# A change to a kernel

A Trainium2 kernel in Tile for eight cores. Each change is traced through the code before it is run; then its result is given, and at the end why.

## The inputs

From the reference program:

~~~python
kernel_name = 'mk_rec_standalone_d1_rec_r8_2bf238'
_drawn_inputs = setup_float32
def setup_float32(seed: int=0):
    np.random.seed(seed)
    _w = jnp.asarray
    def _rec_inputs():
        import jax
        import jax.numpy as jnp
        _rk = jax.random.key(0)
        r_behavior_emb = -0.000161372 + 0.999968 * jax.random.normal(jax.random.fold_in(_rk, 1), (512, 200, 128), jnp.float32)
        r_candidate_emb = 0.00222621 + 0.99962 * jax.random.normal(jax.random.fold_in(_rk, 2), (512, 128), jnp.float32)
        return (r_behavior_emb, r_candidate_emb)
    r_behavior_emb, r_candidate_emb = _rec_inputs()
    def _L0_rec_setup():
        import jax, jax.numpy as jnp
        import numpy as np
        B, S, E = (512, 200, 128)
        ATT_H, MLP_H = (128, 256)
        def _glorot(key, shape):
            fan_in, fan_out = (shape[0], shape[1])
            lim = np.sqrt(6.0 / (fan_in + fan_out)).astype(np.float32)
            return jax.random.uniform(key, shape, jnp.float32, -lim, lim)
        key = jax.random.key(0)
        ks = jax.random.split(key, 10)
        return {'behavior_emb': jax.random.normal(ks[0], (B, S, E), jnp.float32), 'candidate_emb': jax.random.normal(ks[1], (B, E), jnp.float32), 'fc1_w': _glorot(ks[2], (2 * E, ATT_H)), 'fc1_b': jnp.zeros((ATT_H,), jnp.float32), 'fc2_w': _glorot(ks[3], (ATT_H, 1)), 'fc2_b': jnp.zeros((1,), jnp.float32), 'mlp1_w': _glorot(ks[4], (2 * E, MLP_H)), 'mlp1_b': jnp.zeros((MLP_H,), jnp.float32), 'mlp2_w': _glorot(ks[5], (MLP_H, 1)), 'mlp2_b': jnp.zeros((1,), jnp.float32)}
    _L0_rec_all = _L0_rec_setup()
    _L0_rec_in = {k: v for k, v in _L0_rec_all.items() if k in ('fc1_w', 'fc1_b', 'fc2_w', 'fc2_b', 'mlp1_w', 'mlp1_b', 'mlp2_w', 'mlp2_b')}
    del _L0_rec_all
    return {'r_behavior_emb': r_behavior_emb, 'r_candidate_emb': r_candidate_emb, 'L0_rec_fc1_w': _L0_rec_in['fc1_w'], 'L0_rec_fc1_b': _L0_rec_in['fc1_b'], 'L0_rec_fc2_w': _L0_rec_in['fc2_w'], 'L0_rec_fc2_b': _L0_rec_in['fc2_b'], 'L0_rec_mlp1_w': _L0_rec_in['mlp1_w'], 'L0_rec_mlp1_b': _L0_rec_in['mlp1_b'], 'L0_rec_mlp2_w': _L0_rec_in['mlp2_w'], 'L0_rec_mlp2_b': _L0_rec_in['mlp2_b']}
def setup_float32(seed=0):
    import zlib
    import numpy as np
    out = dict(_drawn_inputs(seed))
    spreads = {'L0_rec_fc1_b': (0.0, 0.8), 'L0_rec_mlp1_b': (0.0, 0.1)}
    factors = {}
    for name, (base, spread) in spreads.items():
        noise = np.random.default_rng([zlib.crc32(name.encode()), seed]).standard_normal(out[name].shape)
        drawn = base * np.exp(spread * noise) if base else spread * noise
        out[name] = jnp.asarray(drawn.astype(out[name].dtype))
    for name, factor in factors.items():
        out[name] = (out[name] * factor).astype(out[name].dtype)
    return out
def setup_inputs():
    return {k: jnp.asarray(v).astype(jnp.bfloat16) for k, v in setup_float32(0).items()}
~~~

## The kernel

This version passes the check below.

~~~python
import concourse.bass as bass
from concourse import mybir
F32 = mybir.dt.float32
BF16 = mybir.dt.bfloat16
ALU = mybir.AluOpType
ACTF = mybir.ActivationFunctionType
AX = mybir.AxisListType
ET = mybir.EngineType
NG = 4
NC_ = 25
NCP = 26
SPLITS = [[4, 4, 5, 6, 6], [7, 6, 6, 6], [7, 6, 6, 6], [8, 8, 6, 3]]
LOADS = [[4, 4, 5, 6, 6], [7, 6, 6, 6], [7, 6, 12], [13, 12]]
def input_shard_spec():
    ax = ("core_a", "core_b", "hbm")
    return {"r_behavior_emb": (ax, None, None), "r_candidate_emb": (ax, None)}
def kernel(tc, ins, outs):
    nc = tc.nc
    x = ins["r_behavior_emb"]
    cand = ins["r_candidate_emb"]
    fc1w, fc1b = ins["L0_rec_fc1_w"], ins["L0_rec_fc1_b"]
    fc2w = ins["L0_rec_fc2_w"]
    m1w, m1b = ins["L0_rec_mlp1_w"], ins["L0_rec_mlp1_b"]
    m2w, m2b = ins["L0_rec_mlp2_w"], ins["L0_rec_mlp2_b"]
    out = outs[0]
    xg = x[:, :, :].flatten().rearrange("(g p c e) -> g p c e", g=NG, p=128, c=NC_)
    sbs = []
    for g in range(NG):
        c0 = 0
        for n in SPLITS[g]:
            sbs.append((g, c0, n))
            c0 += n
    NS = len(sbs)
    with (
        tc.sbuf_pool(name="const", bufs=1) as cp,
        tc.sbuf_pool(name="xt", bufs=3) as xtp,
        tc.sbuf_pool(name="hr", bufs=4) as hrp,
        tc.sbuf_pool(name="sm", bufs=2) as smp,
        tc.psum_pool(name="pxt", bufs=2) as pxt,
        tc.psum_pool(name="ph", bufs=2) as php,
        tc.psum_pool(name="ps", bufs=1) as psp,
        tc.psum_pool(name="pu", bufs=1) as pup,
        tc.manual_schedule(engines={ET.PE, ET.DVE, ET.Activation, ET.SP, ET.Pool}),
    ):
        xs = [cp.tile([128, NC_, 128], BF16, name=f"x{g}") for g in range(NG)]
        cnd = cp.tile([64, 128], BF16, name="cnd")
        wfc1 = cp.tile([128, 2, 128], BF16, name="wfc1")
        b1 = cp.tile([128, 1], BF16, name="b1")
        w2 = cp.tile([128, 1], BF16, name="w2")
        mb1 = cp.tile([1, 256], BF16, name="mb1")
        mw2 = cp.tile([128, 2], BF16, name="mw2")
        mb2 = cp.tile([1, 1], BF16, name="mb2")
        wm1 = cp.tile([128, 2, 256], BF16, name="wm1")
        loads = []
        for g in range(NG):
            c0 = 0
            for n in LOADS[g]:
                loads.append((g, c0, n))
                c0 += n
        nc.scalar.dma_start(out=wfc1[:], in_=fc1w[:, :].rearrange("(t e) h -> e t h", t=2))
        for g, c0, n in loads:
            nc.sync.dma_start(out=xs[g][:, c0:c0 + n, :], in_=xg[g, :, c0:c0 + n, :])
        ones = cp.tile([128, 128], BF16, name="ones")
        ident = cp.tile([128, 128], BF16, name="ident")
        maskx = cp.tile([128, 16, NCP], BF16, name="maskx")
        nc.vector.memset(ones[:], 1.0)
        nc.vector.memset(ident[:], 0.0)
        nc.vector.memset(maskx[:], 1.0)
        t1 = [cp.tile([128, 32], F32, name=f"t1_{k}") for k in range(2)]
        Es = [cp.tile([128, NCP], BF16, name=f"E{k}") for k in range(2)]
        for k in range(2):
            nc.vector.memset(t1[k][:], 0.0)
            nc.vector.memset(Es[k][:], 0.0)
        nc.gpsimd.affine_select(out=ident[:], in_=ident[:], pattern=[[-1, 128]], base=0, channel_multiplier=1,
                                compare_op=ALU.not_equal, fill=1.0)
        nc.gpsimd.dma_start(out=cnd[:], in_=cand[:, :])
        nc.gpsimd.dma_start(out=b1[:], in_=fc1b[:].rearrange("(p o) -> p o", o=1))
        nc.gpsimd.dma_start(out=w2[:], in_=fc2w[:, :])
        nc.gpsimd.affine_select(out=maskx[:], in_=maskx[:], pattern=[[-8, 16], [0, NCP]], base=0, channel_multiplier=1,
                                compare_op=ALU.is_ge, fill=0.0)
        nc.gpsimd.affine_select(out=maskx[:], in_=maskx[:], pattern=[[8, 16], [0, NCP]], base=7, channel_multiplier=-1,
                                compare_op=ALU.is_ge, fill=0.0)
        nc.gpsimd.dma_start(out=wm1[:], in_=m1w[:, :].rearrange("(t e) h -> e t h", t=2))
        nc.gpsimd.dma_start(out=mb1[:], in_=m1b[:].rearrange("(o f) -> o f", o=1))
        nc.gpsimd.dma_start(out=mw2[:], in_=m2w[:, :].rearrange("(t p) o -> p (t o)", p=128), allow_slow_non_contiguous=True)
        nc.gpsimd.dma_start(out=mb2[:], in_=m2b[:].rearrange("(p o) -> p o", o=1))
        U = pup.tile([128, 2, 64], F32, name="U")
        warm = psp.tile([128, 512], F32, name="S")
        def warm_up(n):
            wmov = ones[:].rearrange("p (o f) -> p o f", o=1).broadcast_to([128, n, 128])
            nc.tensor.matmul(warm[:, :128 * n].rearrange("p (o f) -> p o f", o=n), ones[:], wmov, start=True, stop=True)
        for n in (4, 4, 4, 4, 2):
            warm_up(n)
        candT = cp.tile([128, 64], BF16, name="candT")
        negc = cp.tile([128, 64], F32, name="negc")
        XT, HR, SP = {}, {}, {}
        def st_T(k):
            g, c0, n = sbs[k]
            pt = pxt.tile([128, 8, 128], BF16, name="pxt")
            for j in range(n):
                nc.tensor.transpose(pt[:, j, :], xs[g][:, c0 + j, :], ident[:])
            xt = xtp.tile([128, 8, 128], BF16, name="xt")
            nc.scalar.copy(xt[:, :n, :].rearrange("p c r -> p (c r)").bitcast(F32),
                           pt[:, :n, :].rearrange("p c r -> p (c r)").bitcast(F32))
            XT[k] = xt
        PH = {}
        def st_F(k):
            g, c0, n = sbs[k]
            ph = php.tile([128, 8, 128], F32, name="ph")
            for j in range(0, n, 4):
                m = min(4, n - j)
                nc.tensor.matmul(ph[:, j:j + m, :], wfc1[:, 0, :], XT[k][:, j:j + m, :], start=True, stop=True)
            PH[k] = ph
        def st_H(k):
            g, c0, n = sbs[k]
            hr = hrp.tile([128, 8, 128], BF16, name="hr")
            nb = negc[:, 16 * g:16 * g + 16].rearrange("p (o b q) -> p o b q", o=1, q=1).broadcast_to([128, n, 16, 8])
            nc.vector.tensor_tensor(hr[:, :n, :].rearrange("p c (b q) -> p c b q", q=8),
                                    PH[k][:, :n, :].rearrange("p c (b q) -> p c b q", q=8), nb, ALU.max)
            HR[k] = hr
        def st_S(k):
            g, c0, n = sbs[k]
            if c0 == 0:
                SP[g] = psp.tile([128, 512], F32, name="S")
            for j in range(n):
                nc.tensor.matmul(SP[g][:, c0 + j:c0 + j + 1], HR[k][:, j, :], w2[:], start=(c0 + j == 0),
                                 stop=(c0 + j == NC_ - 1), skip_group_check=True)
            if c0 + n == NC_ and g < NG - 1:
                ssb = smp.tile([128, NC_], F32, name="ssb")
                nc.scalar.copy(ssb[:], SP[g][:, :NC_])
                SP[g] = ssb
        NM, R, MQ, M4, RF, A_ = {}, {}, {}, {}, {}, {}
        def sm_0(g):
            nc.vector.tensor_reduce(t1[g % 2][:, 0:1], SP[g][:, :NC_], AX.X, ALU.max, negate=True)
        def sm_1(g):
            MQ[g] = smp.tile([128, 32], F32, name="t2")
            nc.vector.transpose(MQ[g][:], t1[g % 2][:])
        def sm_2(g):
            M4[g] = smp.tile([128, 4], F32, name="m4")
            nc.vector.tensor_reduce(M4[g][:], MQ[g][:].rearrange("p (b q) -> p b q", q=8), AX.X, ALU.min)
        def sm_3(g):
            NM[g] = smp.tile([128, 32], F32, name="t4")
            nc.vector.transpose(NM[g][:], M4[g][:].rearrange("p (b q) -> p b q", q=1).broadcast_to([128, 4, 8]))
        def sm_e(g):
            r = smp.tile([128, 1], F32, name="r")
            nc.scalar.activation(Es[g % 2][:, :NC_], SP[g][:, :NC_], ACTF.Exp, bias=NM[g][:, 0:1], accum_out=r[:])
            R[g] = r
        un = cp.tile([128, 64], BF16, name="un")
        def ws(g):
            last = g == NG - 1
            RF[g] = cp.tile([128, 16], BF16, name=f"rf{g}")
            A = A_[g] = cp.tile([128, 16, NCP], BF16, name=f"A{g}")
            eb = Es[g % 2][:].rearrange("p (o c) -> p o c", o=1).broadcast_to([128, 16, NCP])
            if last:
                for a, b in ((0, 12), (12, NCP)):
                    nc.vector.tensor_tensor(A[:, :, a:b], eb[:, :, a:b], maskx[:, :, a:b], ALU.mult)
                nc.scalar.activation(RF[g][:], maskx[:, :, 0], ACTF.Copy, scale=R[g][:])
            else:
                nc.gpsimd.tensor_tensor(A[:], eb, maskx[:], ALU.mult)
                nc.gpsimd.tensor_scalar(RF[g][:], maskx[:, :, 0], R[g][:], None, ALU.mult)
        UL = {}
        def ws_pe(g, a, b):
            if g < NG - 1:
                u = U[:, 0, 16 * g:16 * g + 16]
            else:
                if g not in UL:
                    UL[g] = pxt.tile([128, 16], F32, name="pxt")
                u = UL[g][:]
            for c in range(a, b):
                nc.tensor.matmul(u, xs[g][:, c, :], A_[g][:, :, c], start=(c == 0), stop=(c == NC_ - 1))
        def ws_den(g):
            sv = U[:, 1, 16 * g:16 * g + 16] if g < NG - 1 else SP[g][:, 32:48]
            nc.tensor.matmul(sv, ones[:], RF[g][:], start=True, stop=True, skip_group_check=True)
            return sv
        st_T(0)
        st_T(1)
        pcT = psp.tile([128, 64], BF16, name="S")
        nc.tensor.transpose(pcT[:], cnd[:], ident[:64, :64])
        nc.vector.tensor_copy(candT[:], pcT[:])
        st_F(0)
        pcc = psp.tile([128, 64], F32, name="S")
        nc.tensor.matmul(pcc[:], wfc1[:, 1, :], candT[:], start=True, stop=True)
        nc.vector.tensor_scalar(negc[:], pcc[:], b1[:], -1.0, ALU.add, ALU.mult)
        st_H(0)
        SM = [sm_0, sm_1, sm_2, sm_3]
        stage = {}
        ends = {}
        acc = -1
        for g in range(NG):
            acc += len(SPLITS[g])
            ends[acc] = g
        for k in range(2, NS + 1):
            if k < NS:
                st_T(k)
            st_F(k - 1)
            for g in list(stage):
                for _ in range(2 if g == NG - 2 else 1):
                    s = stage[g]
                    if s < 4:
                        SM[s](g)
                    if s == 3:
                        sm_e(g)
                        ws(g)
                    stage[g] = s + 1
            st_H(k - 1)
            if k >= 3:
                st_S(k - 3)
            if stage.get(0) == 6:
                ws_pe(0, 0, 13)
            if stage.get(0) == 7:
                ws_pe(0, 13, NC_)
                ws_den(0)
            if ends.get(k - 3, NG - 1) < NG - 1:
                stage[ends[k - 3]] = 0
        assert stage[NG - 2] == 4
        one = ones[0:1, 0:64]
        st_S(NS - 2)
        st_S(NS - 1)
        g = NG - 1
        pz = [php.tile([128, 64], F32, name="ph") for t in range(2)]
        for t in range(2):
            nc.tensor.matmul(pz[t][:], wm1[:, 1, 128 * t:128 * t + 128], candT[:], start=True, stop=False)
            nc.tensor.matmul(pz[t][:], mb1[:, 128 * t:128 * t + 128], one, start=False, stop=False)
        pl = pxt.tile([1, 64], F32, name="pxt")
        nc.tensor.matmul(pl[:], mb2[:], one, start=True, stop=False)
        for q in range(1, g):
            ws_pe(q, 0, NC_)
            ws_den(q)
        for f in SM:
            f(g)
        sm_e(g)
        ws(g)
        rc = smp.tile([128, 64], F32, name="rc")
        nc.vector.reciprocal(rc[:, 0:48], U[:, 1, 0:48])
        nc.vector.tensor_tensor(un[:, 0:48], U[:, 0, 0:48], rc[:, 0:48], ALU.mult)
        ws_pe(g, 0, 12)
        sv3 = ws_den(g)
        ws_pe(g, 12, NC_)
        nc.vector.reciprocal(rc[:, 48:64], sv3)
        nc.vector.tensor_tensor(un[:, 48:64], UL[g][:], rc[:, 48:64], ALU.mult)
        z = [smp.tile([128, 64], BF16, name=f"z{t}") for t in range(2)]
        for t in range(2):
            nc.tensor.matmul(pz[t][:], wm1[:, 0, 128 * t:128 * t + 128], un[:], start=False, stop=True)
        nc.scalar.activation(z[0][:], pz[0][:], ACTF.Relu)
        nc.vector.tensor_scalar(z[1][:], pz[1][:], 0.0, None, ALU.max)
        for t in range(2):
            nc.tensor.matmul(pl[:], mw2[:, t:t + 1], z[t][:], start=False, stop=(t == 1))
        lg = smp.tile([1, 64], BF16, name="lg")
        nc.vector.tensor_copy(lg[:], pl[:])
        every = cp.tile([1, 8, 64], BF16, name="every")
        with tc.collective(replica_groups=[list(range(8))], shared_outs=[every[:]], sems=1) as cc:
            (recv,) = cc.sems
            inc = cc.remote_dma_broadcast_einops(every[:], lg[:], remote_sem=recv, repeat="R p f -> S p R f")
            cc.wait_inc(recv, inc, acquire=[every[:]])
        nc.sync.dma_start(out=out[:].rearrange("(o f) -> o f", o=1), in_=every[:].rearrange("p r f -> p (r f)"))
~~~

## The check

Each version is built for the chip and then run in the instruction-level simulator with its race detector on. The run must end, and the outputs must be finite and agree with the reference within bounds. A version can fail by a data race, a semaphore race, a deadlock, NaN or inf, wrong values, a read of memory that it has not written, or a refusal by the build. The simulator fills memory that was never written with NaN and refuses most reads of bytes that still belong to an earlier tile. Tile gives a tile its slot at its first write; tiles of one tag take their slots in the order in which the code first writes them, while other ready work may be reordered; a deadlock over slots is found when the kernel is built. The race detector takes semaphore waits and drains, with what follows from them, as order. Queue order serves between TensorE's matmuls and transposes, except in the row-tile case below; on another engine it does not order a compute instruction's write after an earlier compute instruction's read, whatever the distance. It also counts as data races, when nothing orders them, two engines on one PSUM bank and 32-partition quadrant, reads included; two matmuls from different row tiles of one tiling mode into one bank and quadrant; and two Pool instructions in which different Q7 cores both read or both write the same 16 partitions, the cores being counted from each operand's start partition. A wait on an engine's compute instruction covers its earlier compute instructions. Most reads of SBUF or PSUM bytes last written under another tensor's name are refused, padding included.

## Change 1, to the kernel above

~~~diff
--- before.py
+++ after.py
@@ -9,7 +9,8 @@
 NG = 4
 NC_ = 25
 NCP = 26
-SPLITS = [[4, 4, 5, 6, 6], [7, 6, 6, 6], [7, 6, 6, 6], [8, 8, 6, 3]]
+SPLITS = [[4, 4, 5, 6, 6], [7, 6, 6, 6], [7, 6, 6, 6], [6, 8, 8, 3]]
+POOL_SB = (3, 5, 7, 9, 13)
 LOADS = [[4, 4, 5, 6, 6], [7, 6, 6, 6], [7, 6, 12], [13, 12]]
 def input_shard_spec():
     ax = ("core_a", "core_b", "hbm")
@@ -34,7 +35,8 @@
     with (
         tc.sbuf_pool(name="const", bufs=1) as cp,
         tc.sbuf_pool(name="xt", bufs=3) as xtp,
-        tc.sbuf_pool(name="hr", bufs=4) as hrp,
+        tc.sbuf_pool(name="hr", bufs=6) as hrp,
+        tc.sbuf_pool(name="hb", bufs=2) as hbp,
         tc.sbuf_pool(name="sm", bufs=2) as smp,
         tc.psum_pool(name="pxt", bufs=2) as pxt,
         tc.psum_pool(name="ph", bufs=2) as php,
@@ -92,6 +94,7 @@
         for n in (4, 4, 4, 4, 2):
             warm_up(n)
         candT = cp.tile([128, 64], BF16, name="candT")
+        negb = cp.tile([128, 64], BF16, name="negb")
         negc = cp.tile([128, 64], F32, name="negc")
         XT, HR, SP = {}, {}, {}
         def st_T(k):
@@ -113,19 +116,27 @@
             PH[k] = ph
         def st_H(k):
             g, c0, n = sbs[k]
-            hr = hrp.tile([128, 8, 128], BF16, name="hr")
-            nb = negc[:, 16 * g:16 * g + 16].rearrange("p (o b q) -> p o b q", o=1, q=1).broadcast_to([128, n, 16, 8])
-            nc.vector.tensor_tensor(hr[:, :n, :].rearrange("p c (b q) -> p c b q", q=8),
-                                    PH[k][:, :n, :].rearrange("p c (b q) -> p c b q", q=8), nb, ALU.max)
-            HR[k] = hr
+            hr = HR[k] = hrp.tile([128, 8, 128], BF16, name="hr")
+            ho = hr[:, :n, :].rearrange("p c (b q) -> p c b q", q=8)
+            if k in POOL_SB:
+                hb = hbp.tile([128, 8, 128], BF16, name="hb")
+                nc.scalar.copy(hb[:, :n, :], PH[k][:, :n, :])
+                eng, src, ncv = nc.gpsimd, hb, negb
+            else:
+                eng, src, ncv = nc.vector, PH[k], negc
+            nb = ncv[:, 16 * g:16 * g + 16].rearrange("p (o b q) -> p o b q", o=1, q=1).broadcast_to([128, n, 16, 8])
+            eng.tensor_tensor(ho, src[:, :n, :].rearrange("p c (b q) -> p c b q", q=8), nb, ALU.max)
+        left = [len(s) for s in SPLITS]
         def st_S(k):
             g, c0, n = sbs[k]
-            if c0 == 0:
+            first = g not in SP
+            if first:
                 SP[g] = psp.tile([128, 512], F32, name="S")
+            left[g] -= 1
             for j in range(n):
-                nc.tensor.matmul(SP[g][:, c0 + j:c0 + j + 1], HR[k][:, j, :], w2[:], start=(c0 + j == 0),
-                                 stop=(c0 + j == NC_ - 1), skip_group_check=True)
-            if c0 + n == NC_ and g < NG - 1:
+                nc.tensor.matmul(SP[g][:, c0 + j:c0 + j + 1], HR[k][:, j, :], w2[:], start=first and j == 0,
+                                 stop=left[g] == 0 and j == n - 1, skip_group_check=True)
+            if left[g] == 0 and g < NG - 1:
                 ssb = smp.tile([128, NC_], F32, name="ssb")
                 nc.scalar.copy(ssb[:], SP[g][:, :NC_])
                 SP[g] = ssb
@@ -181,20 +192,19 @@
         pcc = psp.tile([128, 64], F32, name="S")
         nc.tensor.matmul(pcc[:], wfc1[:, 1, :], candT[:], start=True, stop=True)
         nc.vector.tensor_scalar(negc[:], pcc[:], b1[:], -1.0, ALU.add, ALU.mult)
+        nc.vector.tensor_copy(negb[:], negc[:])
         st_H(0)
         SM = [sm_0, sm_1, sm_2, sm_3]
         stage = {}
-        ends = {}
-        acc = -1
-        for g in range(NG):
-            acc += len(SPLITS[g])
-            ends[acc] = g
+        s_at = {}
+        for k in range(NS):
+            s_at.setdefault(k + (5 if k in POOL_SB else 3), []).append(k)
         for k in range(2, NS + 1):
             if k < NS:
                 st_T(k)
             st_F(k - 1)
             for g in list(stage):
-                for _ in range(2 if g == NG - 2 else 1):
+                for _ in range(1 if g == 0 else 2):
                     s = stage[g]
                     if s < 4:
                         SM[s](g)
@@ -203,19 +213,20 @@
                         ws(g)
                     stage[g] = s + 1
             st_H(k - 1)
-            if k >= 3:
-                st_S(k - 3)
-            if stage.get(0) == 6:
-                ws_pe(0, 0, 13)
-            if stage.get(0) == 7:
-                ws_pe(0, 13, NC_)
-                ws_den(0)
-            if ends.get(k - 3, NG - 1) < NG - 1:
-                stage[ends[k - 3]] = 0
-        assert stage[NG - 2] == 4
+            for q in s_at.pop(k, ()):
+                st_S(q)
+                if left[sbs[q][0]] == 0:
+                    stage[sbs[q][0]] = 0
+            for g, w in ((0, 14), (1, 16)):
+                if k == w:
+                    ws_pe(g, 0, 13)
+                elif k == w + 1:
+                    ws_pe(g, 13, NC_)
+                    ws_den(g)
+        rest = sorted(q for v in s_at.values() for q in v)
         one = ones[0:1, 0:64]
-        st_S(NS - 2)
-        st_S(NS - 1)
+        for q in rest:
+            st_S(q)
         g = NG - 1
         pz = [php.tile([128, 64], F32, name="ph") for t in range(2)]
         for t in range(2):
@@ -223,9 +234,8 @@
             nc.tensor.matmul(pz[t][:], mb1[:, 128 * t:128 * t + 128], one, start=False, stop=False)
         pl = pxt.tile([1, 64], F32, name="pxt")
         nc.tensor.matmul(pl[:], mb2[:], one, start=True, stop=False)
-        for q in range(1, g):
-            ws_pe(q, 0, NC_)
-            ws_den(q)
+        ws_pe(g - 1, 0, NC_)
+        ws_den(g - 1)
         for f in SM:
             f(g)
         sm_e(g)
~~~

### Trace

1. The hunks in order.
   - `SPLITS[3]` becomes `[6, 8, 8, 3]`, and `POOL_SB = (3, 5, 7, 9, 13)` is new.
   - Pool `hr` goes from 4 to 6 buffers, and pool `hb` (2 buffers) is new.
   - New `negb`, bf16 `[128, 64]`.
   - `st_H` gets a ScalarE copy of `PH[k]` into `hb`, then a Pool max into `hr`.
   - `st_S` decides `start`, `stop` and the evacuation by `first` and `left`.
   - `tensor_copy(negb, negc)` is added.
   - `ends` is replaced by `s_at`; the softmax runs one step per trip for g = 0 and two for the others.
   - `ws_pe` moves to fixed trips 14 to 17, and the assert goes.
   - The tail loops over `rest`, and its loop of `ws_pe` and `ws_den` over groups 1 and 2 is reduced to group 2.

2. Shapes of the split. 6+8+8+3 = 25, and NS = 5+4+4+4 = 17. Sub-blocks are 0–4, 5–8, 9–12, 13–16. A size of 8 fills `pt` (8·128·2 = 2048 bytes, one bank) and `ph` (4096 bytes, two banks). `st_F` steps by 4, so each matmul covers at most 512 fp32, within one bank. Group 3 is loaded as columns 0–12 and 13–24 of `xs[3]`, and together these write all the columns that the new blocks read.

3. The order of `st_S`. From `k + (5 if k in POOL_SB else 3)`: trip 3: 0; 4: 1; 5: 2; 6: none; 7: 4; 8: 3; 9: 6; 10: 5; 11: 8; 12: 7; 13: 10; 14: 9, 11; 15: 12; 16: none; 17: 14. Left over are 13 and 16 (trips 18, 19) and 15 (trip 18), so `rest` = [13, 15, 16]. All 17 appear once. `HR[q]` is set at trip q+1, before each use.

4. Do two groups meet in the single `S` slot? Group 0 ends at trip 8 with block 3, where `left[0]` reaches 0 and `ssb` is copied. Group 1 opens at trip 9 with block 6 and ends at 12 with block 7. Group 2 opens at 13 with block 10 and ends at 15. Group 3 opens at 17 with block 14. Each evacuation stands in the code before the next tile's first write, so the one slot is handed over without a cycle.

5. Does out-of-order writing spoil the sums? Group 1 starts with block 6, c0 = 7, `start=True` at column 7. The Trainium skill's PSUM page says that such a matmul clears the written-bits of the whole bank on the quadrants written, not only its columns. Columns 0–6 come at trip 10 with `start=False` and clear bits, so they overwrite. Each column is one matmul over K = 128 and nothing is added twice. The same holds for group 3, which starts at column 6. All 25 columns are written before `ssb` or `sm_0(3)` reads `[:, :NC_]`.

6. Values on the Pool path. ScalarE rounds h to bf16, `negb` is the bf16 of `negc`, and Pool takes the max. Rounding is monotone, so max(bf16(h), bf16(n)) = bf16(max(h, n)), which is what VectorE wrote into bf16 `hr`. No shift appears between Pool and VectorE blocks.

7. Are the operands legal? Pool reads `hb` and `negb` and writes `hr`, all SBUF; PSUM is read only by ScalarE. The three free dimensions (n, 16, 8) of the broadcast are those that VectorE uses, one per 3-D pattern after the partition. `hb[:, :n]` alone is written and `src[:, :n]` alone is read, so padding is untouched. `negb` is written whole by VectorE before the first Pool max at trip 4. All operands start at partition 0, so every Q7 core keeps its own 16 partitions in successive Pool instructions.

8. Slots of `hr`, 6 buffers. Block k+6 needs a free slot at trip k+7; `st_S(k)` is coded at k+3 or k+5. Example: block 9 is written at trip 10, block 3 was read at trip 8. Last: block 16 is written at trip 17, block 10 was read at trip 13. Block 13 waits for the tail, and block 19 does not exist. With 6 buffers it is clear.

9. Slots of `hb`, 2 buffers: blocks 3, 5, 7, 9, 13. Block 7's copy waits for Pool's max of 3, block 13's for that of 7. Can Pool be waiting on ScalarE in turn? At trip 14 Pool's queue is `ws(1)`, then the max of 13; `ws(1)` needs `sm_e(1)`, which stands before the `hb` copy of 13 on ScalarE. Every wait points to earlier code, so this ring cannot lock. `ph`: `st_F(k-1)` needs `st_H(k-3)`, coded at trip k-2, whichever engine reads it.

10. The softmax trips. Group 0: set at 8, steps at 9, 10, 11, 12, with `ws(0)` at 12; `ws_pe(0)` at 14. Group 1: set at 12, two steps at 13, two at 14 with `ws(1)`; `ws_pe(1)` at 16. Group 2: set at 15, steps at 16 and 17 with `ws(2)`; `ws_pe(2)` after the loop. So `A_[g]` and `RF[g]` exist at each use, and the removed assert would still hold: `stage[2]` is 4.

11. `t1` and `Es` by parity: group 2's exp at trip 17 rewrites `Es[0]`, last read by Pool's `ws(0)` at trip 12, an access that Tile tracks. The two-buffer `ssb`, `t2`, `m4`, `t4`, `r` tags for group 2 reuse group 0's slots, whose readers were coded by trip 12.

12. The bank of `U`. Order: group 0 columns 0–12 (trip 14), 13–24 then `ws_den(0)` (15), the same for group 1 (16, 17), then group 2 in the tail. Does a `start` fall inside an open sum? Between the two halves of a group no other matmul targets `U`, so no bits are cleared midway. `ws_den` starts only after its sum is complete, and clearing leaves data. VectorE reads `U` only after group 2.

13. Loop variables and space. `for g, w in` rebinds `g`, but `g = NG - 1` follows before `ws_pe(g - 1, ...)`. Growth is 2·2048 + 2·2048 + 128 bytes per partition, small; PSUM tags are unchanged at 2 + 4 + 1 + 1 = 8 banks.

14. Weighing. No step left a fault. The riskiest new access is the Pool write of `hr` with its late, reordered read in `st_S`; it is closed by `bufs=6` with `s_at` at k+5, and for the sums by `start=first and j == 0`. The forecast is that the version ends with right values.

Verdict before the run: it passes the check (chance of passing: 88 in 100).

### Result

The version was refused by the build.

~~~text
AssertionError: tensor_tensor on nc.gpsimd: max with in0 dt.bfloat16, in1 dt.bfloat16 and out dt.bfloat16 has no Pool-engine datapath: with a floating-point out the Pool engine runs only pow, or add, subtract and mult on floating-point inputs (neuron-cc: NCC_IBIR766 "the Pool engine only supports pow/add/subtract/mult for float TensorTensor", or NCC_IXCG966 / NCC_IXCG083 when in0 is a 32- or 64-bit integer); use nc.vector.tensor_tensor
~~~

## Trying a fix

The build refuses a `tensor_tensor` on `nc.gpsimd` with `max` and three bf16 operands: with a floating-point output, Pool runs only pow, or add, subtract and mult on floating-point inputs. The change sets `eng = nc.gpsimd` in `st_H` for `POOL_SB`, then passes `ALU.max`; the first such block is 3, at trip 4. Step 7 checked memories, shapes and partitions, but not the operation. The two `ws` calls use mult. A repair that keeps the Pool path has to produce max(h, n) from legal operations, with the same shift as the VectorE blocks of its group. Since max(h, n) = relu(h - n) + n, Pool can subtract, ScalarE apply Relu, and Pool add n back. Moving the max to VectorE would also be legal, but would give up the Pool path.

~~~diff
--- before.py
+++ after.py
@@ -122,9 +122,12 @@
                 hb = hbp.tile([128, 8, 128], BF16, name="hb")
                 nc.scalar.copy(hb[:, :n, :], PH[k][:, :n, :])
-                eng, src, ncv = nc.gpsimd, hb, negb
+                h4 = hb[:, :n, :].rearrange("p c (b q) -> p c b q", q=8)
+                nb = negb[:, 16 * g:16 * g + 16].rearrange("p (o b q) -> p o b q", o=1, q=1).broadcast_to([128, n, 16, 8])
+                nc.gpsimd.tensor_tensor(ho, h4, nb, ALU.subtract)
+                nc.scalar.activation(hb[:, :n, :], hr[:, :n, :], ACTF.Relu)
+                nc.gpsimd.tensor_tensor(ho, h4, nb, ALU.add)
             else:
-                eng, src, ncv = nc.vector, PH[k], negc
-            nb = ncv[:, 16 * g:16 * g + 16].rearrange("p (o b q) -> p o b q", o=1, q=1).broadcast_to([128, n, 16, 8])
-            eng.tensor_tensor(ho, src[:, :n, :].rearrange("p c (b q) -> p c b q", q=8), nb, ALU.max)
+                nb = negc[:, 16 * g:16 * g + 16].rearrange("p (o b q) -> p o b q", o=1, q=1).broadcast_to([128, n, 16, 8])
+                nc.vector.tensor_tensor(ho, PH[k][:, :n, :].rearrange("p c (b q) -> p c b q", q=8), nb, ALU.max)
         left = [len(s) for s in SPLITS]
         def st_S(k):
~~~

In `st_H` Pool now runs only subtract and add on bf16, which the message allows. The three-step chain reuses `hb` and `hr`, so SBUF does not grow, and each wait points to earlier code, including Relu behind `sm_e(1)` at trip 14. The sums keep one shift. The new risks are up to two extra bf16 roundings in five of 17 blocks, and a fault further on that the refusal hid; both look small. Chance of passing: 86 in 100.

The patched version passed the check.

The patched version passes, though it was not run on a chip. The patch cures the fault: in `st_H` Pool runs subtract and add (its mult in `ws` is unchanged), and all five `POOL_SB` blocks stay there. It gives up the single Pool operation after one ScalarE copy, and adds a ScalarE Relu, a second Pool operation and two bf16 roundings. The run shows that the outputs are within the bounds; it does not show that the Pool blocks equal what VectorE would have written. The printed code shows no other place to mend.

## Why change 1 failed

The operation and the dtypes decide the case: a floating-point `tensor_tensor` may be legal in memory, shape and partitions and still have no Pool datapath. That rule comes from the message. Before the change this max was issued on `nc.vector`, and the Pool `tensor_tensor` that fills `A` was protected by its `ALU.mult`.

On a chip. The build refuses this version, so no program exists and nothing reaches a chip.

The trace in hindsight. Step 7 went wrong. Its question was "Are the operands legal?", and the operation was left out of the answer. It was assumed that an operation VectorE accepts is available on Pool for the same dtypes.

Step 6 made this easier to miss: it proved the max exact after rounding, which is true but does not show that Pool can run it. That proof does not carry over to the patched version, which rounds the difference and then the sum.

The printed code gave a hint: the Pool `tensor_tensor` and `tensor_scalar` in `ws` use `ALU.mult`, and every `ALU.max` was on `nc.vector`. The Trainium skill's GPSIMD page lists elementwise add, mul and max together and sends all three to VectorE, without setting max apart; on max the message is stricter.

The counts in steps 3, 8 and 10 hold on recounting, except that step 3's "`HR[q]` is set at trip q+1" misses block 0, set before the loop. Step 14's "No step left a fault" falls with step 7.

To carry over. When a change moves an elementwise `tensor_tensor` from `nc.vector` to `nc.gpsimd`, check the ALU operation together with the input and output dtypes, not only the operands' memory and shape: by this message, with a floating-point output, max is refused there, while pow is allowed, and so are add, subtract and mult on floating-point inputs.
